# A change to a kernel

A Trainium2 kernel in raw Bass. Each change is traced through the code before it is run; then its result is given, and at the end why.

## The inputs

From the reference program:

~~~python
kernel_name = 'mk_vit_tower_cls_d2_tok_img768_r4_31c7b2'
~~~

The reference program's inputs, by name, type and shape:

~~~text
x: float32 [32, 3, 128, 128]
cls_tok: float32 [1, 1, 192]
L0_tok_a1_n1g: float32 [147]
L0_tok_a1_n1b: float32 [147]
L0_tok_a1_kqvw: float32 [147, 192]
L0_tok_a1_kqvb: float32 [192]
L0_tok_a1_projw: float32 [64, 64]
L0_tok_a1_projb: float32 [64]
L0_tok_a1_n2g: float32 [64]
L0_tok_a1_n2b: float32 [64]
L0_tok_a1_w1: float32 [64, 64]
L0_tok_a1_b1: float32 [64]
L0_tok_a1_w2: float32 [64, 64]
L0_tok_a1_b2: float32 [64]
L0_tok_a1_w: float32 [32, 64]
L0_tok_a2_n1g: float32 [576]
L0_tok_a2_n1b: float32 [576]
L0_tok_a2_kqvw: float32 [576, 192]
L0_tok_a2_kqvb: float32 [192]
L0_tok_a2_projw: float32 [64, 64]
L0_tok_a2_projb: float32 [64]
L0_tok_a2_n2g: float32 [64]
L0_tok_a2_n2b: float32 [64]
L0_tok_a2_w1: float32 [64, 64]
L0_tok_a2_b1: float32 [64]
L0_tok_a2_w2: float32 [64, 64]
L0_tok_a2_b2: float32 [64]
L0_tok_a2_w: float32 [32, 64]
L0_tok_proj_w: float32 [576, 192]
L0_tok_proj_b: float32 [192]
L0_attn_QW_w: float32 [192, 192]
L0_attn_QW_b: float32 [192]
L0_attn_KW_w: float32 [192, 192]
L0_attn_KW_b: float32 [192]
L0_attn_VW_w: float32 [192, 192]
L0_attn_VW_b: float32 [192]
L0_attn_OW_w: float32 [192, 192]
L0_attn_OW_b: float32 [192]
L0_ffn_ln1_g: float32 [192]
L0_ffn_ln1_b: float32 [192]
L0_ffn_qkv_w: float32 [576, 192]
L0_ffn_proj_w: float32 [192, 192]
L0_ffn_proj_b: float32 [192]
L0_ffn_ln2_g: float32 [192]
L0_ffn_ln2_b: float32 [192]
L0_ffn_gate_w: float32 [8, 192]
L0_ffn_gate_b: float32 [8]
L0_ffn_w1: float32 [8, 768, 192]
L0_ffn_b1: float32 [8, 768]
L0_ffn_w2: float32 [8, 192, 768]
L0_ffn_b2: float32 [8, 192]
L1_attn_A_w1: float32 [192, 384]
L1_attn_A_b1: float32 [384]
L1_attn_A_w2: float32 [384, 16]
L1_attn_A_b2: float32 [16]
L1_attn_B_w1: float32 [192, 384]
L1_attn_B_b1: float32 [384]
L1_attn_B_w2: float32 [384, 16]
L1_attn_B_b2: float32 [16]
L1_attn_C_w1: float32 [192, 384]
L1_attn_C_b1: float32 [384]
L1_attn_C_w2: float32 [384, 16]
L1_attn_C_b2: float32 [16]
L1_attn_d_w1: float32 [192, 192]
L1_attn_d_b1: float32 [192]
L1_attn_d_w2: float32 [192, 192]
L1_attn_d_b2: float32 [192]
L1_attn_D_param: float32 [192]
L1_attn_log_dt: float32 [192]
L1_ffn_Wg: float32 [8, 192]
L1_ffn_bg: float32 [8]
L1_ffn_W1: float32 [8, 469, 192]
L1_ffn_W2: float32 [8, 469, 192]
L1_ffn_W3: float32 [8, 192, 469]
~~~

## The kernel

This version passes the check below. Parts that the changes do not touch are left out, as marked.

~~~python
from contextlib import ExitStack
import concourse.bass as bass
from concourse import mybir
from concourse.alu_op_type import AluOpType as ALU
ACT = mybir.ActivationFunctionType
F32 = mybir.dt.float32
I32, U32 = mybir.dt.int32, mybir.dt.uint32
AX_X = mybir.AxisListType.X
PARTS = 128
BANK = 512
IMAGES, CHANNELS, SIDE = 32, 3, 128
EMB, FEATS = 64, 32
# ... lines 13 to 18 left out
def wait(eng, sem, n):
    if not isinstance(n, int) or n > 0:
        eng.wait_ge(sem, n)
class Stage:
    def __init__(self, nc, ctx, name):
        self.nc, self.ctx, self.name = nc, ctx, name
    def sbuf(self, name, shape, dtype=F32):
        return self.ctx.enter_context(self.nc.sbuf_tensor(f"{self.name}_{name}", shape, dtype))
    def psum(self):
        return self.ctx.enter_context(self.nc.psum_tensor(f"{self.name}_psum", [PARTS, 8 * BANK], F32))
    def sem(self, name):
        return self.nc.alloc_semaphore(name=f"{self.name}_{name}")
# ... lines 31 to 35 left out
class Later:
    KT = [(0, 128), (128, 128), (256, 128), (384, 128), (512, 65)]
    TAPS, DIM_IN = 9, 576
    def __init__(self, nc, ctx, src, w, pw, pb):
        self.nc, self.src, self.w, self.pw, self.pb = nc, src, w, pw, pb
        st = Stage(nc, ctx, "a2w")
# ... lines 42 to 58 left out
        self.s_clear, self.s_w, self.s_raw, self.s_brow, self.s_gain, self.s_turn, self.s_wt, self.s_feat = (
            st.sem(n) for n in ("clear", "w", "raw", "brow", "gain", "turn", "wt", "feat"))
        self.s_x = [st.sem(f"x{p}") for p in range(2)]
# ... lines 62 to 172 left out
def patches(nc, name, image, rows_c, dst, w, later):
    quads, tiles, steps = 2, 8, IMAGES
    KERN, MAIN, REM, SLOT = 147, 126, 21, 32
# ... lines 176 to 181 left out
    with ExitStack() as ctx:
        st = Stage(nc, ctx, name)
        ps = st.psum()
# ... lines 185 to 197 left out
        stats = st.sbuf("stats", [PARTS, tiles, 6])
# ... lines 199 to 207 left out
        s = {n: st.sem(n) for n in names}
# ... lines 209 to 215 left out
        def statistics(dve, i, p):
            wait(dve, s["aggr"], tiles * i)
            dve.wait_ge(s["x_in%d" % p], twice(16 * IN_DMAS, i, p))
            for j in range(tiles):
                nc.vector.bn_stats(stats[:, j, :], window(p, j)).then_inc(s["stat"], 1)
        def aggregate(dve, i):
# ... lines 222 to 224 left out
            for j in range(tiles):
                nc.vector.bn_aggr(mv[:, j, :], stats[:, j, :]).then_inc(s["aggr"], 1)
# ... lines 227 to 253 left out
        with ExitStack() as ctx2:
            s2 = Stage(nc, ctx2, name + "_prep")
            s_w, s_v, s_id, s_small, s_clear, s_mask, s_raw, s_gain, s_mean, s_wide, s_kq, s_kqs, s_feat, s_wb, s_b1, s_row, s_gb, s_pad = (
                s2.sem(n) for n in ("w", "v", "id", "small", "clear", "mask", "raw", "gain", "mean", "wide", "kq", "kqs", "feat", "wb", "b1", "row", "gb", "pad"))
# ... lines 258 to 267 left out
            sel = s2.sbuf("sel", [1, PARTS])
# ... lines 269 to 277 left out
            block = ctx2.enter_context(nc.Block())
            NG, NW, NV = 2, 13, 10
            @block.sync
            def _(sp):
                ctx2.enter_context(nc.allow_non_contiguous_dma(reason="columns of a few hundred gains and biases"))
# ... lines 283 to 306 left out
            def _(act):
                copy(act, 0, 0)
                act.wait_ge(s["edge"], 1)
                for end in (0, SIDE + 2):
                    act.dma_start(dram(rows_c, end * LINE, [(IMG, IMAGES), (1, 2 * LINE)]), zeros[:]).then_inc(s_pad, 16)
                copy(act, 1, 1)
                act.wait_ge(s_pad, 32)
                for i in range(EARLY):
                    act.wait_ge(s["edge"], i + 2)
                    load(act, i, i)
# ... lines 317 to 344 left out
            def _(dve):
# ... lines 346 to 355 left out
                nc.vector.memset(sel[:], 0.0)
# ... lines 357 to 361 left out
                nc.vector.memset(sel[:].rearrange("p (r c) -> p r c", c=SLOT)[:, :, 0:1], 1.0).then_inc(s_wide, 1)
# ... lines 363 to 399 left out
            def _(pe):
# ... lines 401 to 410 left out
                nc.tensor.matmul(rem, sel[:], kqvb[:], start=False, stop=False)
                nc.tensor.matmul(rem[:, 2 * EMB:3 * EMB], sel[:], pbrow[:], start=False, stop=False).then_inc(s_raw, 1)
# ... lines 413 to 454 left out
        def bank(b, n=BANK):
# ... lines 456 to 473 left out
        block = ctx.enter_context(nc.Block())
# ... lines 475 to 509 left out
        def _(pool):
            def body(t, p):
                l = t - 3
                if live(t) and not (isinstance(t, int) and t == 0):
                    scale(pool, t, p)
                if live(l):
                    wait(pool, s["norm2"], l)
                    inverse_root(pool, l, "aggr2", "eps2", "rstd2", mv2, rstd2)
                    pool.wait_ge(s["y"], l + 1)
                    wait(pool, s["fin"], l)
                    nc.gpsimd.tensor_tensor(yb[:], y[:], spread(b2[:], 1, tiles), ALU.add).then_inc(s["yb"], 1)
                if isinstance(t, int) and t == 4:
                    later.clear(pool)
            schedule(pool, body, 3)
        @block.vector
        def _(dve):
# ... lines 526 to 542 left out
            def attend(i, p):
# ... lines 544 to 556 left out
                for j in range(tiles):
                    nc.vector.bn_stats(stats2[:, j, :], y[:, j, :]).then_inc(s["stat2"], 1)
# ... lines 559 to 778 left out
DIM, SEQ, HALF = 192, 65, 96
TOKENS = IMAGES * SEQ
TILE, NTILE = 104, 20
def tokens(nc, later, dst, h0, cls, rows, known, ahead):
# ... lines 783 to 789 left out
    with ExitStack() as ctx:
        st = Stage(nc, ctx, "a2")
        ps = st.psum()
# ... lines 793 to 797 left out
        stats = st.sbuf("stats", [PARTS, tiles, 2, 6])
# ... lines 799 to 821 left out
        s = {n: st.sem(n) for n in names}
        PIECES, PER = 5, NTILE // 5
        needs = [(TILE * PER * (q + 1) + 2 * SEQ - 1) // (2 * SEQ) for q in range(PIECES)]
        def bank(b, n=BANK):
# ... lines 826 to 834 left out
        block = ctx.enter_context(nc.Block())
# ... lines 836 to 922 left out
        def _(dve):
            def statistics(i):
                wait(dve, s["aggr"], tiles * i)
                dve.wait_ge(later.s_x[i % 2], 16 * IN_DMAS * (i // 2 + 1))
                for j in range(tiles):
                    for h in range(2):
                        last = nc.vector.bn_stats(stats[:, j, h, :], X[i % 2][:, j, 288 * h:288 * h + 288])
                    last.then_inc(s["stat"], 1)
            def aggregate(i):
# ... lines 932 to 935 left out
                for j in range(tiles):
                    nc.vector.bn_aggr(mv[i % 2][:, j, :], stats[:, j, :, :].rearrange("p a b -> p (a b)")).then_inc(s["aggr"], 1)
# ... lines 938 to 971 left out
            def statistics_y(i):
                dve.wait_ge(s["y"], i + 1)
                wait(dve, s["aggr2"], tiles * i)
                for j in range(tiles):
                    nc.vector.bn_stats(stats2[:, j, :], y[:, j, :]).then_inc(s["stat2"], 1)
# ... lines 977 to 1003 left out
            def rows_known(q):
                dve.wait_ge(s[f"rows{q}"], 16)
                for i in range(PER * q, PER * q + PER):
                    nc.vector.bn_stats(known[:, i, :], rows[:, i, :]).then_inc(s["known"], 1)
# ... lines 1008 to 1258 left out
def moments(nc, dve, stats, tmp, s, base):
    a = [stats[:, :, n] for n in range(6)]
# ... lines 1261 to 1269 left out
HEADS = 12
class AttentionWeights:
    def __init__(self, nc, ctx, name, w, second):
        st = Stage(nc, ctx, name)
# ... lines 1274 to 1278 left out
        self.s_w = st.sem("w")
# ... lines 1280 to 1302 left out
def attention(nc, name, raw, rows, known, stats, w, wts, second, fetch=None, ahead=None):
    HG = 6
    with ExitStack() as ctx:
        st = Stage(nc, ctx, name)
        ident = st.sbuf("ident", [PARTS, PARTS])
        WO = st.sbuf("WO", [HALF + 1, 2, DIM])
# ... lines 1309 to 1313 left out
        oT = st.sbuf("oT", [HALF + 1, 2, TOKENS])
        v = st.sbuf("v", [SEQ, IMAGES, DIM])
        with ExitStack() as ctx2:
            s2 = Stage(nc, ctx2, name + "_prep")
            ps = s2.psum()
# ... lines 1319 to 1326 left out
            s_w, s_mask, s_own, s_t, s_ts, s_c, s_g, s_qk, s_e, s_f, s_v, s_vs = (
                s2.sem(n) for n in ("w", "mask", "own", "t", "ts", "c", "g", "qk", "e", "f", "v", "vs"))
# ... lines 1329 to 1331 left out
            block = ctx2.enter_context(nc.Block())
# ... lines 1333 to 1339 left out
            def _(sp):
                sp.dma_start(WO[HALF:HALF + 1, 1, :], dram(w["b"]["o"], 0, [(DIM, 1), (1, DIM)])).then_inc(s_w, 16)
                sp.dma_start(rawo[:], dram(*wts.weight("o", 0), [(DIM, HALF), (HALF * DIM, 2), (1, DIM)])).then_inc(s_w, 16)
                if fetch:
                    fetch(sp)
            @block.gpsimd
            def _(pool):
                norm.constants(pool)
                nc.gpsimd.memset(mask[:], 1.0).then_inc(s_mask, 1)
                pool.wait_ge(s_mask, 1)
                nc.gpsimd.affine_select(out=mask[:], in_=mask[:], compare_op=ALU.is_ge, fill=0.0, base=0,
                                        pattern=[[-16, HG]], channel_multiplier=1).then_inc(s_mask, 1)
                pool.wait_ge(s_mask, 2)
                nc.gpsimd.affine_select(out=mask[:], in_=mask[:], compare_op=ALU.is_ge, fill=0.0, base=15,
                                        pattern=[[16, HG]], channel_multiplier=-1).then_inc(s_mask, 1)
                norm.roots(pool)
                pool.wait_ge(norm.root, len(norm.PIECES) * (2 if second else 1))
                nc.gpsimd.memset(oT[HALF:HALF + 1, :, :], 1.0)
                pool.wait_ge(s_own, 2)
                for c in range(NCH):
                    pool.wait_ge(s_e, 3 * (c + 1))
                    pool.wait_ge(s_f, 3 * (c + 1))
                    at = slice(COLS * c, COLS * c + COLS)
                    for e in range(2):
                        nc.gpsimd.tensor_scalar(kown[:, :, e, at], kT[:, :, at], own[:, e:e + 1], None, ALU.mult)
# ... lines 1365 to 1431 left out
            def _(act):
# ... lines 1433 to 1440 left out
                    nc.scalar.copy(W[p0:p0 + EMB, 1, 0:4 * PARTS].rearrange("p (b c) -> p b c", c=PARTS), turned[0:EMB, :, 1, :]).then_inc(s_ts, 1)
                act.wait_ge(s_t, 2)
                tail = ps[:, (WB + 2) * BANK:(WB + 2) * BANK + PARTS].rearrange("p (k c) -> p k c", k=2)
                nc.scalar.copy(W[:, 0, 4 * PARTS:], tail[:, 0, :]).then_inc(s_ts, 1)
                for p0 in (0, EMB):
                    nc.scalar.copy(W[p0:p0 + EMB, 1, 4 * PARTS:], tail[0:EMB, 1, :]).then_inc(s_ts, 1)
                act.wait_ge(s_t, 3)
                nc.scalar.copy(WO[0:HALF, :, :].rearrange("p k (e c) -> p k e c", e=2),
                               ps[0:HALF, (WB + 3) * BANK:(WB + 3) * BANK + 384].rearrange("p (k e c) -> p k e c", k=2, e=2)).then_inc(s_ts, 1)
                if second:
                    act.wait_ge(s_t, 4)
                    for kb in range(2):
                        nc.scalar.activation(W[:, kb, :], W[:, kb, :], ACT.Identity, scale=g[:, kb:kb + 1]).then_inc(s_g, 1)
                    nc.scalar.copy(bq[:], ps[:, 0:3]).then_inc(s_g, 1)
                    nc.scalar.copy(vb[:], ps[0:SEQ, 3 * BANK:3 * BANK + DIM]).then_inc(s_g, 1)
                def last_keys(c):
                    for b in range(3):
                        act.wait_ge(s_qk, 3 * c + b + 1)
                        nc.scalar.activation(kept(kT[32 * b:32 * b + 32, 1, COLS * c:COLS * c + COLS], b), made(b)[HALF:PARTS], ACT.Identity,
                                             bias=bq[HALF:PARTS, b:b + 1]).then_inc(s_f, 1)
                norm.copy(act, last_keys)
            @block.vector
            def _(dve):
                def owners():
                    dve.wait_ge(s_mask, 3)
                    for e in range(2):
                        nc.vector.reduce_sum(own[:, e:e + 1], mask[:, e::2], axis=AX_X).then_inc(s_own, 1)
                norm.normalise(dve, owners)
                wts.arrived(dve)
                if second:
                    dve.wait_ge(s_g, 4)
                for c in range(NCH):
                    for b, to in enumerate((qT[:, 0], qT[:, 1], kT[:, 0])):
                        dve.wait_ge(s_qk, 3 * c + b + 1)
                        nc.vector.tensor_scalar(kept(to[:, COLS * c:COLS * c + COLS], b), made(b)[0:HALF], bq[0:HALF, b:b + 1], None, ALU.add).then_inc(s_e, 1)
                    if second:
                        norm.keep(dve, norm.PER * c, norm.PER * (c + 1))
                for n in range(IMAGES // 4):
                    dve.wait_ge(s_v, 2 * (n + 1))
                    for h in range(2):
                        bank = 2 * (n % 4) + h
                        nc.vector.tensor_tensor(v[:, 4 * n + h:4 * n + 4:2, :], ps[0:SEQ, bank * BANK:bank * BANK + 2 * DIM].rearrange("p (x c) -> p x c", x=2),
                                                spread(vb[:], 1, 2), ALU.add).then_inc(s_vs, 1)
        with ExitStack() as ctx2:
            s2 = Stage(nc, ctx2, name + "_images")
            ps = s2.psum()
            PAIRS, MAIN, SLOTS = IMAGES // 2, SEQ - 1, HEADS
            LATE = IMAGES * SLOTS // PARTS
            mx = s2.sbuf("mx", [PARTS, SLOTS])
            sums = s2.sbuf("sums", [PARTS, SLOTS])
            rs = [s2.sbuf(f"rs{p}", [PARTS, SLOTS]) for p in range(2)]
            S = [s2.sbuf(f"S{p}", [PARTS, SLOTS, SEQ]) for p in range(2)]
            E = [s2.sbuf(f"E{p}", [PARTS, SLOTS, SEQ]) for p in range(2)]
            P = [s2.sbuf(f"P{p}", [PARTS, SLOTS, SEQ]) for p in range(2)]
            pT = [s2.sbuf(f"pT{p}", [SEQ, SLOTS, 2, SEQ]) for p in range(2)]
            odd = s2.sbuf("odd", [HALF, 2, 2, SEQ])
            lateq = s2.sbuf("lateq", [HALF, 2, IMAGES, HG])
            lateS = s2.sbuf("lateS", [SEQ, IMAGES * SLOTS])
            lmx, lsum, lrs = (s2.sbuf(n, [PARTS, LATE]) for n in ("lmx", "lsum", "lrs"))
# ... lines 1500 to 1507 stand in the diff
            bR = ps[:, 7 * BANK:7 * BANK + LATE * SEQ].rearrange("p (b k) -> p b k", k=SEQ)
            block = ctx2.enter_context(nc.Block())
            if ahead:
                @block.sync
                def _(sp):
                    ahead(sp)
            @block.gpsimd
            def _(pool):
                for t in range(PAIRS + 3):
                    n, m = t - 2, t - 3
                    if 0 <= m < PAIRS:
                        pool.wait_ge(s["lT"], 1)
                        wait(pool, s["av"], m - 1)
                        nc.gpsimd.tensor_copy(pT[m % 2][:, :, :, MAIN], lateP[:, 2 * m * SLOTS:2 * (m + 1) * SLOTS].rearrange("p (n s) -> p s n", n=2)).then_inc(s["late"], 1)
                    if 0 <= n < PAIRS:
                        pool.wait_ge(s["rs"], n + 1)
                        wait(pool, s["pt"], 3 * (n - 1))
                        nc.gpsimd.tensor_tensor(P[n % 2][:], E[n % 2][:], spread(rs[n % 2][:], 2, SEQ), ALU.mult).then_inc(s["p"], 1)
            @block.vector
# ... lines 1527 to 1533 stand in the diff
                        wait(dve, s["rs"], n)
                        nc.vector.reduce_sum(sums[:], E[n % 2][:], axis=AX_X).then_inc(s["sum"], 1)
                        dve.wait_ge(s["sum"], n + 1)
                        wait(dve, s["p"], n - 1)
                        nc.vector.reciprocal(rs[n % 2][:], sums[:]).then_inc(s["rs"], 1)
                    if 0 <= m < PAIRS:
                        dve.wait_ge(s["odd"], m + 1)
# ... lines 1541 to 1546 stand in the diff
                        dve.wait_ge(s["mx"], t + 1)
                        wait(dve, s["exp"], t - 1)
                        nc.vector.tensor_tensor(S[t % 2][:].rearrange("p (j x) k -> p j x k", j=3), bS,
                                                spread(mx[:].rearrange("p (j x) -> p j x", j=3), 3, SEQ), ALU.subtract).then_inc(s["sub"], 1)
                    if t == 1:
                        dve.wait_ge(s["lrow"], 1)
                        nc.vector.reduce_max(lmx[:], bR, axis=AX_X).then_inc(s["lmx"], 1)
                        dve.wait_ge(s["lmx"], 1)
                        nc.vector.tensor_tensor(lS[:], bR, spread(lmx[:], 2, SEQ), ALU.subtract).then_inc(s["lsub"], 1)
                    if t == 2:
                        dve.wait_ge(s["lexp"], 1)
                        nc.vector.reduce_sum(lsum[:], lE[:], axis=AX_X).then_inc(s["lsum"], 1)
                        dve.wait_ge(s["lsum"], 1)
                        nc.vector.reciprocal(lrs[:], lsum[:]).then_inc(s["lrs"], 1)
                        dve.wait_ge(s["lrs"], 1)
                        nc.vector.tensor_tensor(lE[:], lE[:], spread(lrs[:], 2, SEQ), ALU.mult).then_inc(s["lp"], 1)
            @block.scalar
            def _(act):
                for t in range(PAIRS + 4):
                    n, m = t - 3, t - 4
                    if 0 <= n < PAIRS:
                        wait(act, s["av"], n - 1)
                        for b in range(3):
                            act.wait_ge(s["pt"], 3 * n + b + 1)
                            nc.scalar.copy(pT[n % 2][:, 4 * b:4 * b + 4, :, 0:MAIN],
                                           ps[0:SEQ, (3 + b) * BANK:(4 + b) * BANK].rearrange("p (s n q) -> p s n q", n=2, q=MAIN)).then_inc(s["pts"], 1)
                    if 0 <= m < PAIRS:
                        act.wait_ge(s["av"], m + 1)
                        wait(act, s["sel"], m)
                        nc.scalar.activation(odd[:], bA[:, :, :, 1, :], ACT.Copy, scale=own[:, 1:2]).then_inc(s["odd"], 1)
                    if t < PAIRS:
                        act.wait_ge(s["sub"], t + 1)
                        wait(act, s["p"], t - 1)
                        wait(act, s["sum"], t - 1)
                        nc.scalar.activation(E[t % 2][:], S[t % 2][:], ACT.Exp, scale=0.25).then_inc(s["exp"], 1)
                    if t == 0:
                        act.wait_ge(s["lsc"], 1)
                        nc.scalar.copy(lateS[:], bL).then_inc(s["lcol"], 1)
                    if t == 1:
                        act.wait_ge(s["lsub"], 1)
                        nc.scalar.activation(lE[:], lS[:], ACT.Exp, scale=0.25).then_inc(s["lexp"], 1)
                    if t == 2:
                        act.wait_ge(s["lback"], 1)
# ... lines 1590 to 1595 stand in the diff
                        wait(pe, s["sub"], t)
                        for g in range(2):
                            for i in range(2):
                                at = SEQ * (2 * t + i)
                                for j in range(3):
                                    c = j * BANK + 2 * SEQ * g
                                    last = nc.tensor.matmul(ps[MAIN * i:MAIN * i + MAIN, c:c + 2 * SEQ].rearrange("p (e k) -> p e k", e=2),
                                                            qT[32 * j:32 * j + 32, g, at:at + MAIN], kown[32 * j:32 * j + 32, g, :, at:at + SEQ],
                                                            start=True, stop=True)
                        last.then_inc(s["sc"], 1)
                    if t == 0:
                        pe.wait_ge(s["lq"], 1)
                        for i in range(IMAGES):
                            for g in range(2):
                                last = nc.tensor.matmul(bL.rearrange("p (i j g e) -> p i g j e", i=IMAGES, j=3, g=2)[:, i, g, :, :], kT[:, g, SEQ * i:SEQ * i + SEQ],
                                                        lateq[:, g, i, :].rearrange("p (j e) -> p j e", j=3), start=True, stop=True)
                        last.then_inc(s["lsc"], 1)
                    if t == 1:
                        pe.wait_ge(s["lcol"], 1)
                        for b in range(LATE):
                            last = nc.tensor.transpose(bR[:, b, :], lateS[:, PARTS * b:PARTS * b + PARTS], ident[0:SEQ, 0:SEQ])
                        last.then_inc(s["lrow"], 1)
                    if t == 2:
                        pe.wait_ge(s["lp"], 1)
                        for b in range(LATE):
                            last = nc.tensor.transpose(bL[:, PARTS * b:PARTS * b + PARTS], lE[:, b, :], ident[:])
                        last.then_inc(s["lback"], 1)
                    if 0 <= n < PAIRS:
                        pe.wait_ge(s["p"], n + 1)
                        for b in range(3):
                            wait(pe, s["pts"], 3 * (n - 1) + b + 1 if n else 0)
                            for x in range(4):
                                last = nc.tensor.transpose(ps[0:SEQ, (3 + b) * BANK + PARTS * x:(3 + b) * BANK + PARTS * x + PARTS], P[n % 2][:, 4 * b + x, :], ident[:])
                            last.then_inc(s["pt"], 1)
                    if 0 <= m < PAIRS:
# ... lines 1631 to 1665 stand in the diff
    PER = 4
    COPIES = 2 * (NTILE // PER)
    PIECES = [(0, 4), (4, 12), (12, 20)]
    def __init__(self, nc, st, ps, src, rows, xT, ident, xn, affine=None, raw=None, known=None, halves=True):
        self.nc, self.ps, self.src, self.rows, self.xT, self.ident, self.xn = nc, ps, src, rows, xT, ident, xn
        self.affine, self.raw = affine, raw
        self.known, self.halves = known, halves
        self.stats = st.sbuf("norm_stats", [TILE, NTILE, 6]) if known is None else None
        self.tmp = st.sbuf("norm_tmp", [TILE, 4, NTILE])
        self.rstd1 = st.sbuf("norm_rstd1", [TILE, NTILE]) if raw is not None else None
        self.rstd = st.sbuf("norm_rstd", [TILE, NTILE])
        self.mhalf = st.sbuf("norm_mhalf", [TILE, NTILE])
        self.gb = st.sbuf("norm_gb", [HALF, 2, 2])
        self.loaded, self.gains, self.ident_done, self.consts, self.stat, self.moment, self.root, self.normed, self.in_psum, self.turned = (
            st.sem("norm_" + n) for n in ("loaded", "gains", "ident", "consts", "stat", "moment", "root", "normed", "in_psum", "turned"))
    def load(self, sp):
        if self.src is not None:
            sp.dma_start(self.rows[:], dram(self.src, 0, [(DIM, TILE), (TILE * DIM, NTILE), (1, DIM)])).then_inc(self.loaded, 16)
        if self.affine:
            with self.nc.allow_non_contiguous_dma(reason="columns of the norm's gain and bias"):
                for n in range(2):
                    for kb in range(2):
                        sp.dma_start(self.gb[:, n, kb:kb + 1], dram(self.affine[n], HALF * kb, [(1, HALF), (1, 1)])).then_inc(self.gains, 16)
    def constants(self, pool):
        make_identity(self.nc, pool, self.ident, self.ident_done)
        self.nc.gpsimd.memset(self.mhalf[:], -0.5).then_inc(self.consts, 1)
    def ones(self, act, other=None):
        act.wait_ge(self.consts, 1)
        for to in (self.xT if self.halves else None, other):
            if to is not None:
                self.nc.scalar.mul(to[HALF:HALF + 1, :, :].rearrange("p a c -> p (a c)"), self.mhalf[HALF:HALF + 1, 0:1].broadcast_to([1, 2 * TOKENS]), -2.0)
    def roots(self, pool):
        pool.wait_ge(self.consts, 1)
        pool.wait_ge(self.moment, 7 if self.raw is None else 8)
        for n, out in ((2, self.rstd),) if self.raw is None else ((3, self.rstd), (2, self.rstd1)):
            for a, b in self.PIECES:
                self.nc.gpsimd.tensor_tensor(out[:, a:b], self.tmp[:, n, a:b], self.mhalf[:, a:b], ALU.pow).then_inc(self.root, 1)
    def normalise(self, dve, meanwhile=None):
        nc, tmp = self.nc, self.tmp
        frm = self.rows if self.raw is None else self.raw
        if self.src is not None:
            dve.wait_ge(self.loaded, 16)
        stats = self.known
        if stats is None:
            stats = self.stats
            for i in range(NTILE):
                nc.vector.bn_stats(stats[:, i, :], frm[:, i, :]).then_inc(self.stat, 1)
            dve.wait_ge(self.stat, NTILE)
        moments(nc, dve, stats[:], [tmp[:, n, :] for n in range(3)], self.moment, 0)
        if self.raw is not None:
            dve.wait_ge(self.moment, 7)
            nc.vector.tensor_scalar(tmp[:, 3, :], tmp[:, 2, :], 1.0 + EPS, -EPS, ALU.mult, ALU.add).then_inc(self.moment, 1)
        if meanwhile:
            meanwhile()
        for n, (a, b) in enumerate(self.PIECES):
            dve.wait_ge(self.root, n + 1)
            for i in range(a, b):
                nc.vector.tensor_scalar(self.xn[:, i, :], frm[:, i, :], tmp[:, 0, i:i + 1], self.rstd[:, i:i + 1], ALU.subtract, ALU.mult).then_inc(self.normed, 1)
    def keep(self, dve, a, b):
# ... lines 1725 to 1766 left out
def state_space(nc, name, rows, known, stats, gains, bandc, w, fetch):
# ... lines 1768 to 1781 left out
    with ExitStack() as ctx:
        st = Stage(nc, ctx, name)
# ... lines 1784 to 1790 left out
        s_rep = st.sem("rep")
        with ExitStack() as ctx2:
            s2 = Stage(nc, ctx2, name + "_mlp")
# ... lines 1794 to 1809 left out
            ps = s2.psum()
            norm = NormedColumns(nc, s2, ps, None, rows, xT, ident, xn, known=known)
            s_w, s_l1, s_act, s_l2, s_e2, s_sc, s_dt, s_c, s_edge, s_one, s_dtr, s_sel, s_exp, s_cl, s_ln, s_gain, s_skip = (
                s2.sem(n) for n in ("w", "l1", "act", "l2", "e2", "sc", "dt", "c", "edge", "one", "dtr", "sel", "exp", "cl", "ln", "gain", "skip"))
            block = ctx2.enter_context(nc.Block())
# ... lines 1815 to 1817 left out
            def _(sp):
                ctx2.enter_context(nc.allow_non_contiguous_dma(reason="columns of biases"))
# ... lines 1820 to 1852 left out
            def _(pool):
                norm.constants(pool)
                norm.roots(pool)
                pool.wait_ge(norm.normed, NTILE)
                nc.gpsimd.memset(EW[0:HALF, :, :], 0.0).then_inc(s_one, 1)
                pool.wait_ge(s_one, 1)
                for kb in range(2):
                    hot = EW[0:HALF, NCH // 2 * kb:NCH // 2 * (kb + 1), :].rearrange("p j (n r) -> p j n r", r=8)
                    nc.gpsimd.affine_select(out=hot, in_=hot, compare_op=ALU.not_equal, fill=-1.0, base=0,
                                            pattern=[[-8, NCH // 2], [0, STATE], [-1, 8]], channel_multiplier=1).then_inc(s_one, 1)
                nc.gpsimd.memset(G[:].rearrange("p k (i c) -> p k i c", c=SPAN)[:, :, :, 0:1], 0.0).then_inc(s_edge, 1)
                nc.gpsimd.memset(ST[0:HALF].rearrange("p k (i c) -> p k i c", c=SPAN)[:, :, :, 0:1], OFF).then_inc(s_edge, 1)
                nc.gpsimd.memset(ST[HALF:HALF + STATE].rearrange("p k (i c) -> p k i c", c=SPAN)[:, :, :, 0:1], 0.0).then_inc(s_edge, 1)
                nc.gpsimd.memset(BC[:].rearrange("p (i c) -> p i c", c=SPAN)[:, :, 0:1], 0.0).then_inc(s_edge, 1)
# ... lines 1867 to 1972 left out
        with ExitStack() as ctx2:
            s2 = Stage(nc, ctx2, name + "_scan")
            ps = s2.psum()
# ... lines 1976 to 1980 left out
            s_gr = [s2.sem(f"gr{p}") for p in range(NEWEST)]
            s_e, s_coef, s_x, s_scan, s_prod, s_acc, s_ev, s_lay, s_ld = (
                s2.sem(n) for n in ("e", "coef", "x", "scan", "prod", "acc", "ev", "lay", "ld"))
# ... lines 1984 to 1988 left out
            block = ctx2.enter_context(nc.Block())
            @block.sync
            def _(sp):
                def lay_out(e):
                    h, q = divmod(e, NCH // 4)
                    sp.wait_ge(s_ev, e + 1)
                    for g in range(4):
                        at = 4 * SEQ * (4 * h + g)
                        sp.dma_start(yT[32 * (q % 3):32 * (q % 3) + 32, q // 3, at:at + 4 * SEQ], yS[32 * g:32 * g + 32, e, :]).then_inc(s_lay, 16)
                for n in range(UNITS):
                    h, j, _ = unit(n)
                    wait(sp, s_x, n - NEWEST + 1)
                    sp.sem_inc(s_ld, 1)
                    sp.dma_start(grep[n % NEWEST][:], dram(gains, 8 * j * COLS + HCOLS * h, [(0, STATE), (COLS, 8), (1, HCOLS)])).then_inc(s_gr[n % NEWEST], 16)
                    if n % 4 == 1 and n >= 9:
                        lay_out((n - 9) // 4)
                for e in range(UNITS // 4 - 2, UNITS // 4):
                    lay_out(e)
                sp.wait_ge(s_lay, 16 * UNITS)
            @block.gpsimd
            def _(pool):
                pool.wait_ge(s_rep, 32)
                for n in range(UNITS):
                    _, _, cols = unit(n)
                    pool.wait_ge(s_scan, n + 1)
                    wait(pool, s_acc, n - 1)
                    nc.gpsimd.tensor_tensor(prod[n % 2][:], S[n % 2][:], crep[:, cols], ALU.mult).then_inc(s_prod, 1)
            @block.vector
            def _(dve):
                dve.wait_ge(s_rep, 32)
                def inputs(n):
                    _, _, cols = unit(n)
                    dve.wait_ge(s_gr[n % NEWEST], 16 * (n // NEWEST + 1))
                    wait(dve, s_scan, n - 1)
                    nc.vector.tensor_tensor(X[n % 2][:], grep[n % NEWEST][:], brep[:, cols], ALU.mult).then_inc(s_x, 1)
                inputs(0)
                for n in range(UNITS):
                    dve.wait_ge(s_coef, n + 1)
                    dve.wait_ge(s_x, n + 1)
                    wait(dve, s_prod, n - 1)
                    nc.vector.tensor_tensor_scan(S[n % 2][:], X[n % 2][:], E[n % 2], 0.0, ALU.add, ALU.mult).then_inc(s_scan, 1)
                    if n + 1 < UNITS:
                        inputs(n + 1)
            @block.scalar
            def _(act):
                def evacuate(e):
                    act.wait_ge(s_acc, 4 * (e + 1))
                    nc.scalar.copy(yS[:, e, :].rearrange("p (i c) -> p i c", c=SEQ), tokens(Y[e % 2])).then_inc(s_ev, 1)
                for n in range(UNITS):
                    act.wait_ge(s_e, n + 1)
                    nc.scalar.activation(E[n % 2], E[n % 2], ACT.Exp).then_inc(s_coef, 1)
                    if n % 4 == 2 and n >= 6:
                        evacuate((n - 6) // 4)
                evacuate(UNITS // 4 - 1)
# ... lines 2043 to 2064 left out
        with ExitStack() as ctx2:
            s2 = Stage(nc, ctx2, name + "_last")
            ps = s2.psum()
            s_t, s_res = s2.sem("t"), s2.sem("res")
            block = ctx2.enter_context(nc.Block())
            @block.tensor
            def _(pe):
                for i in range(NTILE):
                    wait(pe, s_res, i - 7)
                    for kb in range(2):
                        c = (i % 8) * BANK + HALF * kb
                        last = nc.tensor.transpose(ps[0:TILE, c:c + HALF], yT[:, kb, TILE * i:TILE * i + TILE], ident[0:HALF, 0:HALF])
                    last.then_inc(s_t, 1)
            @block.vector
            def _(dve):
                for i in range(NTILE):
                    dve.wait_ge(s_t, i + 1)
                    nc.vector.tensor_tensor(rows[:, i, :], ps[0:TILE, (i % 8) * BANK:(i % 8) * BANK + DIM], rows[:, i, :], ALU.add).then_inc(s_res, 1)
                    if i >= 1:
                        dve.wait_ge(s_res, i)
                        nc.vector.bn_stats(stats[:, i - 1, :], rows[:, i - 1, :])
                dve.wait_ge(s_res, NTILE)
                nc.vector.bn_stats(stats[:, NTILE - 1, :], rows[:, NTILE - 1, :])
EXPERTS = 8
class RawExperts:
    def __init__(self, nc, ctx, name, w, gated, depth):
        st = Stage(nc, ctx, name)
# ... lines 2092 to 2094 left out
        self.whole, self.left = self.hidden // PARTS, self.hidden % PARTS
        nft = self.whole + (1 if self.left else 0)
        self.first = [st.sbuf(f"first{p}", [PARTS, self.parts, nft, DIM]) for p in range(depth)]
        self.second = [st.sbuf(f"second{p}", [HALF, 2, self.hidden]) for p in range(depth)]
        self.s_in = [st.sem(f"in{p}") for p in range(depth)]
        self.ndma = self.parts * (2 if self.left else 1) + 1
    def load(self, eng, e):
        p, rest = e % self.depth, self.whole * PARTS
        for part in range(self.parts):
            frm = self.w["w1"][part]
            eng.dma_start(self.first[p][:, part, 0:self.whole, :],
                          dram(frm, e * (self.hidden * DIM), [(DIM, PARTS), (PARTS * DIM, self.whole), (1, DIM)])).then_inc(self.s_in[p], 16)
            if self.left:
                eng.dma_start(self.first[p][0:self.left, part, self.whole, :], dram(frm, e * (self.hidden * DIM) + rest * DIM, [(DIM, self.left), (1, DIM)])).then_inc(self.s_in[p], 16)
# ... lines 2109 to 2111 left out
def experts(nc, name, rows, base, h_out, known, stats, xs, ys, w, gated, early):
# ... lines 2113 to 2122 left out
    with ExitStack() as ctx:
        st = Stage(nc, ctx, name)
# ... lines 2125 to 2135 left out
        with ExitStack() as ctx2:
            s2 = Stage(nc, ctx2, name + "_route")
            xT = s2.sbuf("xT", [TILE, 2, TOKENS])
            xn = s2.sbuf("xn", [TILE, NTILE, DIM])
            ps = s2.psum()
# ... lines 2141 to 2180 left out
            s_g, s_keep, s_zero, s_gt, s_gts, s_lg, s_cst, s_v, s_oh, s_rank, s_slot, s_exp, s_inv, s_up = (
                s2.sem(n) for n in ("g", "keep", "zero", "gt", "gts", "lg", "cst", "v", "oh", "rank", "slot", "exp", "inv", "up"))
            parts1 = 2 if gated else 1
            s_b, s_t, s_e, s_gate = s2.sem("b"), s2.sem("t"), s2.sem("e"), s2.sem("gate")
            whole = hidden // PARTS
            left = hidden - whole * PARTS
# ... lines 2187 to 2196 left out
            block = ctx2.enter_context(nc.Block())
# ... lines 2198 to 2223 left out
            def _(pool):
                norm.constants(pool)
                nc.gpsimd.iota(order_i[:], pattern=[[-1, EXPERTS]], base=EXPERTS, channel_multiplier=0)
                nc.gpsimd.iota(thr_i[:], pattern=[[PARTS, NTH]], base=0, channel_multiplier=0)
                nc.gpsimd.iota(lane_i[:], pattern=[[1, PARTS]], base=0, channel_multiplier=0)
                nc.gpsimd.iota(tile_i[:], pattern=[[1, ntiles]], base=0, channel_multiplier=0)
                for k in range(slots):
                    nc.gpsimd.iota(token_i[k][:], pattern=[[TILE, NTILE]], base=1 + ROWS * k, channel_multiplier=1)
                nc.gpsimd.iota(tn_i[:], pattern=[[1, ntiles]], base=0, channel_multiplier=0).then_inc(s_cst, 1)
                pool.wait_ge(s_cst, 1)
                nc.gpsimd.memset(upper[:], 1.0).then_inc(s_up, 1)
                nc.gpsimd.memset(ones[:], 1.0)
                pool.wait_ge(s_up, 1)
                nc.gpsimd.affine_select(out=upper[:], in_=upper[:], compare_op=ALU.is_gt, fill=0.0, base=0,
                                        pattern=[[1, TILE]], channel_multiplier=-1).then_inc(s_up, 1)
                nc.gpsimd.memset(zeros[:], 0.0).then_inc(s_zero, 1)
                norm.roots(pool)
# ... lines 2241 to 2380 left out
            def _(act):
                def body(e):
                    for n, (kind, a, kb, ts) in enumerate(jobs):
                        act.wait_ge(s_t, njobs * e + n + 1)
                        b = (3 + n % nbanks) * BANK
                        if kind == 1:
                            c0 = a * hidden + ts[0][0]
                            k = sum(x[1] for x in ts)
# ... lines 2389 to 2410 left out
        with ExitStack() as ctx2:
            s2 = Stage(nc, ctx2, name + "_tiles")
            ps = s2.psum()
# ... lines 2414 to 2422 left out
            s_in = [s2.sem(f"in{p}") for p in range(RING)]
            s_mine = [s2.sem(f"mine{p}") for p in range(RING)]
            s_out = [s2.sem(f"out{p}") for p in range(2)]
            s_gb, s_xt, s_xts, s_xu, s_l1, s_g1, s_g2, s_gt, s_gts, s_l2, s_y = (
                s2.sem(n) for n in ("gb", "xt", "xts", "xu", "l1", "g1", "g2", "gt", "gts", "l2", "y"))
# ... lines 2428 to 2454 left out
            block = ctx2.enter_context(nc.Block())
            if not gated:
                @block.sync
                def _(sp):
                    with nc.allow_non_contiguous_dma(reason="columns of the norm's gain and bias"):
                        for n, m in enumerate(("lng", "lnb")):
                            sp.dma_start(gb[:, n, 0:1], dram(w[m], 0, [(1, PARTS), (1, 1)])).then_inc(s_gb, 16)
                            sp.dma_start(gb[0:EMB, n, 1:2], dram(w[m], PARTS, [(1, EMB), (1, 1)])).then_inc(s_gb, 16)
                    def body(t, n):
                        if live(t):
                            wait(sp, s_g1, 2 * (t - RING + 1))
                            e = expert(sp, t)
                            sp.dma_start(mine[n][:], W1[:, bass.ds(e, 1), :].rearrange("p a c -> p (a c)")).then_inc(s_mine[n], 16)
                    schedule(sp, body)
            else:
                @block.sync
                def _(sp):
                    def body(t, n):
                        if live(t):
                            wait(sp, s_l1, 2 * (t - RING + 1))
                            e = expert(sp, t)
                            sp.dma_start(mine[n][:], W1r[:, bass.ds(e, 1), :].rearrange("p a c -> p (a c)")).then_inc(s_mine[n], 16)
                    schedule(sp, body)
# ... lines 2478 to 2659 left out
        with ExitStack() as ctx2:
            s2 = Stage(nc, ctx2, name + "_sum")
# ... lines 2662 to 2664 left out
            s_ga = [[s2.sem(f"ga{k}{i}") for i in range(PIECES)] for k in range(slots)]
            s_v = s2.sem("v")
            block = ctx2.enter_context(nc.Block())
            @block.sync
            def _(sp):
                for q in range(PIECES):
                    for k in range(slots):
                        sp.dma_start(Yg[k][:, per * q:per * q + per, :],
                                     dram(ys, (ROWS * k + 1 + TILE * per * q) * DIM, [(DIM, TILE), (TILE * DIM, per), (1, DIM)])).then_inc(s_ga[k][q], 16)
            @block.vector
            def _(dve):
                n = 0
                for q in range(PIECES):
                    for k in range(slots):
                        dve.wait_ge(s_ga[k][q], 16)
                        wait(dve, s_v, n)
                        for i in range(per * q, per * q + per):
                            nc.vector.scalar_tensor_tensor(rows[:, i, :], Yg[k][:, i, :], score[k][:, i:i + 1], rows[:, i, :], ALU.mult, ALU.add).then_inc(s_v, 1)
                            n += 1
                    dve.wait_ge(s_v, n)
                    for i in range(per * q, per * q + per):
                        nc.vector.bn_stats(stats[:, i, :], rows[:, i, :])
def tower(nc, a, out):
# ... lines 2688 to 2708 left out
    with nc.sbuf_tensor("stats_a", [TILE, NTILE, 6], F32) as stats_a, nc.sbuf_tensor("stats_b", [TILE, NTILE, 6], F32) as stats_b, \
            nc.sbuf_tensor("h_b", [TILE, NTILE, DIM], F32) as h_b:
        with nc.sbuf_tensor("h_a", [TILE, NTILE, DIM], F32) as h_a, nc.cleanup_on_exit(), ExitStack() as ctx:
# ... lines 2712 to 2716 left out
            with nc.cleanup_on_exit(), ExitStack() as ctx2:
                atw = AttentionWeights(nc, ctx2, "atw", first, False)
                with nc.cleanup_on_exit(), ExitStack() as ctx3:
# ... lines 2720 to 2730 left out
        with nc.cleanup_on_exit(), ExitStack() as ctx:
# ... lines 2732 to 2749 left out
~~~

## The check

Each version is built for the chip and then run in the instruction-level simulator with its race detector on. The run must end, and the outputs must be finite and agree with the reference within bounds. A version can fail by a data race, a semaphore race, a deadlock, NaN or inf, wrong values, a read of memory that it has not written, or a refusal by the build. The simulator fills memory that was never written with NaN and refuses most reads of bytes that still belong to an earlier tile.

## Change 1, to the kernel above

~~~diff
--- before.py
+++ after.py
@@ -1500,8 +1500,15 @@
             lS, lE = (s2.sbuf(n, [PARTS, LATE, SEQ]) for n in ("lS", "lE"))
             lateP = s2.sbuf("lateP", [SEQ, IMAGES * SLOTS])
             names = ("sc", "mx", "sub", "exp", "sum", "rs", "p", "pt", "pts", "late", "av", "odd", "sel",
-                     "lq", "lsc", "lcol", "lrow", "lmx", "lsub", "lexp", "lsum", "lrs", "lp", "lback", "lT")
+                     "lq", "lsc", "lcol", "lrow", "lmx", "lsub", "lexp", "lsum", "lrs", "lp", "lback", "lT", "pr", "res")
             s = {n: s2.sem(n) for n in names}
+            OUT = BANK - DIM
+            def whole(t):
+                return [i for i in range(NTILE) if (TILE * (i + 1) - 1) // (2 * SEQ) == t - 5]
+            def added(t):
+                return sum(len(whole(x)) for x in range(t))
+            def projected(i):
+                return ps[0:TILE, (6 + i % 2) * BANK + OUT:(7 + i % 2) * BANK]
             bS = ps[:, 0:3 * BANK].rearrange("p (j c) -> p j c", j=3)[:, :, 0:4 * SEQ].rearrange("p j (x k) -> p j x k", k=SEQ)
             bA = ps[0:HALF, 6 * BANK:8 * BANK].rearrange("p (n c) -> p n c", n=2)[:, :, 0:4 * SEQ].rearrange("p n (g e q) -> p n g e q", g=2, e=2)
             bL = ps[0:SEQ, 6 * BANK:6 * BANK + IMAGES * SLOTS]
@@ -1527,7 +1534,7 @@
             def _(dve):
                 last = qT[:].rearrange("p g (i s) -> p g i s", s=SEQ)[:, :, :, MAIN]
                 nc.vector.tensor_tensor(lateq[:], spread(last, 3, HG), spread(spread(mask[:], 1, IMAGES), 1, 2), ALU.mult).then_inc(s["lq"], 1)
-                for t in range(PAIRS + 5):
+                for t in range(PAIRS + 6):
                     n, m = t - 2, t - 5
                     if 0 <= n < PAIRS:
                         dve.wait_ge(s["exp"], n + 1)
@@ -1541,6 +1548,12 @@
                         for i in range(2):
                             last = nc.vector.scalar_tensor_tensor(oT[0:HALF, :, SEQ * (2 * m + i):SEQ * (2 * m + i + 1)], bA[:, i, :, 0, :], own[:, 0:1], odd[:, i, :, :], ALU.mult, ALU.add)
                         last.then_inc(s["sel"], 1)
+                    for i in whole(t - 1):
+                        dve.wait_ge(s["pr"], i + 1)
+                        nc.vector.tensor_tensor(rows[:, i, :], projected(i), rows[:, i, :], ALU.add).then_inc(s["res"], 1)
+                    for i in whole(t - 1):
+                        dve.wait_ge(s["res"], i + 1)
+                        nc.vector.bn_stats(stats[:, i, :], rows[:, i, :])
                     if t < PAIRS:
                         dve.wait_ge(s["sc"], t + 1)
                         nc.vector.reduce_max(mx[:].rearrange("p (j x) -> p j x", j=3), bS, axis=AX_X).then_inc(s["mx"], 1)
@@ -1590,6 +1603,11 @@
                         nc.scalar.copy(lateP[:], bL).then_inc(s["lT"], 1)
             @block.tensor
             def _(pe):
+                def project(t):
+                    for i in whole(t):
+                        for kb in range(2):
+                            last = nc.tensor.matmul(projected(i), oT[0:HALF + kb, kb, TILE * i:TILE * i + TILE], WO[0:HALF + kb, kb, :], start=(kb == 0), stop=(kb == 1))
+                        last.then_inc(s["pr"], 1)
                 for t in range(PAIRS + 4):
                     n, m = t - 3, t - 4
                     if t < PAIRS:
@@ -1631,35 +1649,17 @@
                         pe.wait_ge(s["pts"], 3 * (m + 1))
                         pe.wait_ge(s["late"], m + 1)
                         wait(pe, s["sel"], m)
+                        wait(pe, s["res"], added(t))
+                        project(t)
                         for i in range(2):
                             for g in range(2):
                                 for j in range(3):
                                     last = nc.tensor.matmul(bA[32 * j:32 * j + 32, i, g, :, :], v[:, 2 * m + i, 32 * (3 * g + j):32 * (3 * g + j) + 32],
                                                             pT[m % 2][:, 4 * j + 2 * g:4 * j + 2 * g + 2, i, :], start=True, stop=True)
                         last.then_inc(s["av"], 1)
-        with ExitStack() as ctx2:
-            s2 = Stage(nc, ctx2, name + "_last")
-            ps = s2.psum()
-            s_pr, s_res = s2.sem("pr"), s2.sem("res")
-            block = ctx2.enter_context(nc.Block())
-            @block.tensor
-            def _(pe):
-                for i in range(NTILE):
-                    wait(pe, s_res, i - 7)
-                    for kb in range(2):
-                        last = nc.tensor.matmul(ps[0:TILE, (i % 8) * BANK:(i % 8) * BANK + DIM], oT[0:HALF + kb, kb, TILE * i:TILE * i + TILE],
-                                                WO[0:HALF + kb, kb, :], start=(kb == 0), stop=(kb == 1))
-                    last.then_inc(s_pr, 1)
-            @block.vector
-            def _(dve):
-                for i in range(NTILE):
-                    dve.wait_ge(s_pr, i + 1)
-                    nc.vector.tensor_tensor(rows[:, i, :], ps[0:TILE, (i % 8) * BANK:(i % 8) * BANK + DIM], rows[:, i, :], ALU.add).then_inc(s_res, 1)
-                    if i >= 1:
-                        dve.wait_ge(s_res, i)
-                        nc.vector.bn_stats(stats[:, i - 1, :], rows[:, i - 1, :])
-                dve.wait_ge(s_res, NTILE)
-                nc.vector.bn_stats(stats[:, NTILE - 1, :], rows[:, NTILE - 1, :])
+                pe.wait_ge(s["sel"], PAIRS)
+                pe.wait_ge(s["res"], added(PAIRS + 4))
+                project(PAIRS + 4)
 STATE = 16
 class NormedColumns:
     BANKS = 2
~~~

### Trace

1. The hunks, in order.
- Names: semaphores `pr` and `res` join the images stage. `OUT = 512 - 192 = 320`. `whole(t)` lists tiles, `added(t)` counts earlier ones, and `projected(i)` is columns 320:512 of bank 6 + i%2 on 104 partitions.
- DVE loop: range grows from PAIRS+5 to PAIRS+6.
- DVE body: after the `sel` section, adds of `projected(i)` into `rows`, then `bn_stats` into `stats`.
- PE: `project(t)` is defined, with two matmuls per tile and an increment of `pr`.
- PE body: a wait on `res` and `project(t)` before the value matmuls. After the loop come waits on `sel` and `res`, then `project(20)`. The `_last` stage with its PSUM, semaphores and block goes.

2. Are all tiles covered once? The pair is (104(i+1)-1)//130. For i = 0..19 this gives 0, 1, 2, 3, 3, 4, 5, 6, 7, 7, 8, 9, 10, 11, 11, 12, 13, 14, 15, 15. `whole(t)` takes pair t-5. So whole(5)=[0], whole(8)=[3,4], whole(13)=[9+1=10], whole(19)=[17], whole(20)=[18,19]. The PE loop ends at t=19 and the tail does t=20. DVE runs t up to 21 and uses whole(t-1), so it reaches whole(20). All 20 are covered, in ascending order on both engines, so `pr` reaches 20 and `res` reaches 20.

3. Is `oT` complete before `project(t)` reads it? At PE t, m = t-4 and `wait(pe, s["sel"], m)` asks for t-4, meaning pairs 0..t-5. At t=5: sel >= 1, pair 0, columns 0:130 are written; tile 0 reads 0:104. At t=8: sel >= 4, columns 0:520; tiles 3 and 4 read up to column 520, exactly the end. At t=19: sel >= 15, columns 0:1950; tile 17 reads 1768:1872. In the tail sel >= 16, columns 0:2080, and tile 19 ends at 2080. The increment sits on the second of two DVE instructions; the Trainium skill's PSUM page calls the VectorE queue strict FIFO and says engine-attached updates fire on completion. Row 96 of `oT` was set by `nc.gpsimd.memset(oT[HALF:HALF + 1...` in the preceding prep block, and `WO` there too; the old last block took both in the same way, across a block end. Closed.

4. Does the write of pair t-4 into `oT` run under `project(t)`? DVE writes it only after `odd` >= t-3, which follows `av` >= t-3, incremented after `project(t)` on PE. The columns are disjoint as well.

5. Do the PSUM bytes overlap? `bA` uses columns 0:260 of banks 6 and 7, and the projections 320:512. `bR` is 3*65 = 195 columns of bank 7. `bL` is 32*12 = 384 columns of bank 6, so 320:384 is shared with `projected` of even tiles. The last reader of `bL` is ACT's `lateP` copy, which increments `lT`; Pool waits `lT` before `late`, and PE waits `late` before the first projection at t=5. Ordered. Each projection stays within 2 KiB, so one bank.

6. Could DVE read `projected(i)` while PE writes `bA` in the same bank? Bytes differ, but the PSUM page of the Trainium skill makes bank × quadrant the unit of collision. After `pr` at PE t, the value matmuls into banks 6 and 7 follow with no wait. DVE handles whole(t) at its step t+1, where m = t-4, and first executes `dve.wait_ge(s["odd"], m + 1)`, i.e. t-3. That needs ACT's activation after `av` >= t-3, so those matmuls and the ACT read are finished. Concretely for tile 0: PE t=5 projects and then raises av to 2; DVE step 6 waits odd >= 2. The bank is quiet when the add reads it.

7. Could the next PE writes hit that read? At PE t+1 the wait is `added(t+1)`, all tiles through whole(t). At t=6 res >= 1; at t=9 res >= 5; at t=19 added(19) = 17, tiles 0..16; in the tail added(20) = 18. Each value is what DVE has produced by its step of the same number. ACT's next `odd` needs the next `av`, which comes after that wait, so no ACT read meets the DVE read either.

8. DVE step 21 has m = 16 and no `odd` wait. PE's tail has already waited sel >= 16, so every `bA` access is over. It writes tile 18 in bank 6 and tile 19 in bank 7; DVE may read bank 6 after pr >= 19 while PE writes bank 7. These are different banks. In two-tile rounds such as 3, 4 the parity differs too: banks 7, 6.

9. Does `project(t)` in turn collide with earlier readers of `bA`? `sel` >= t-4 shows DVE finished with pair t-5, and that instruction waited for `odd` t-4, so ACT had finished. The wait precedes `project(t)`. Closed.

10. Accumulation bits: kb=0 has start=True, kb=1 follows directly with start=False on the same output, and nothing clears bits between them. The later `bA` starts clear bits over the bank but not data, as the PSUM page says, and the projection's group has ended. The projection's own start clears bits of `bA`, whose groups are each a single finished matmul. Values stand.

11. Is there a cycle? PE t needs DVE step t up through the adds. DVE step t needs exp t-1 (ACT step t-2), p t-3 (Pool step t-2), odd t-4 (ACT step t-1, from PE t-1) and the `pr` of whole(t-1) (PE t-1). Nothing there needs PE t. DVE's `sc` wait for step t comes later and PE issued those scores before its own wait. In the tail: av 16 at PE t=19, odd 16 at ACT step 19, sel 16 at DVE step 20, res 18 in the same step, then tiles 18, 19 and DVE step 21. It ends.

12. `rows` and `stats`: the add reads one PSUM and one SBUF operand and writes SBUF, legal for DVE. `bn_stats` waits `res` >= i+1 from its own engine before reading. `res` and `pr` each have one in-order incrementer. The earlier readers of `rows` and `known` lie in the prep block. The body of `ahead` is left out, as is `fetch`; nothing printed shows either touching `rows` or `stats`.

13. Weighing: semaphore count is unchanged in total and PSUM use shrinks by a stage. The riskiest access is the DVE read of `projected(i)` in a bank PE still fills with values; it is closed by the `odd` wait before it and `wait(pe, s["res"], added(t))` after it. The forecast is that the check is met.

Verdict before the run: it passes the check (chance of passing: 91 in 100).

### Result

The version passed the check. It also gave the right result on a Trainium2 chip.

## Why change 1 passed

A near version failed with a data race:

~~~text
PsumBankConflict: PSUM bank conflict (core 0): Activation READ(at_images_psum) and the earlier PE WRITE(at_images_psum) both use PSUM bank 6, partitions 0-31, and nothing orders them: the earlier instruction is PE instruction #2963 and engine Activation is only synchronized with PE instructions through #2961.
Prior Instruction I-8300 :  PE Matmult out=[dt.float32@at_images_psum_set+3392:[[4096, 104], [1, 192]]] in=[dt.float32@at_WO_set+192:[[384, 97], [1, 192]], dt.float32@at_oT_set+2080:[[4160, 97], [1, 104]]] start_tensor_calc=False stop_tensor_calc=True tile_size=(128, 128) tile_position=(0, 0)  update:S[at_images_pr]++1
[cut]
~~~

From that version to this one (the hunks that bear on the fault; 4 others are left out):

~~~diff
--- before.py
+++ after.py
@@ -1602,5 +1604,10 @@
             @block.tensor
             def _(pe):
-                for t in range(PAIRS + 6):
+                def project(t):
+                    for i in whole(t):
+                        for kb in range(2):
+                            last = nc.tensor.matmul(projected(i), oT[0:HALF + kb, kb, TILE * i:TILE * i + TILE], WO[0:HALF + kb, kb, :], start=(kb == 0), stop=(kb == 1))
+                        last.then_inc(s["pr"], 1)
+                for t in range(PAIRS + 4):
                     n, m = t - 3, t - 4
                     if t < PAIRS:
@@ -1643,4 +1650,6 @@
                         pe.wait_ge(s["late"], m + 1)
                         wait(pe, s["sel"], m)
+                        wait(pe, s["res"], added(t))
+                        project(t)
                         for i in range(2):
                             for g in range(2):
@@ -1649,10 +1658,7 @@
                                                             pT[m % 2][:, 4 * j + 2 * g:4 * j + 2 * g + 2, i, :], start=True, stop=True)
                         last.then_inc(s["av"], 1)
-                    for i in whole(t):
-                        pe.wait_ge(s["sel"], t - 5)
-                        wait(pe, s["res"], i - 1)
-                        for kb in range(2):
-                            last = nc.tensor.matmul(projected(i), oT[0:HALF + kb, kb, TILE * i:TILE * i + TILE], WO[0:HALF + kb, kb, :], start=(kb == 0), stop=(kb == 1))
-                        last.then_inc(s["pr"], 1)
+                pe.wait_ge(s["sel"], PAIRS)
+                pe.wait_ge(s["res"], added(PAIRS + 4))
+                project(PAIRS + 4)
 STATE = 16
 class NormedColumns:
~~~

The fragile place is PSUM banks 6 and 7, where `projected(i)` (columns 320:512) shares a bank with `bA` (columns 0:260). The rule is bank × quadrant, not bytes; the Trainium skill's PSUM page states it and the message applies it.

In the near version the projections followed `last.then_inc(s["av"], 1)`. ACT's `act.wait_ge(s["av"], m + 1)` then released the read of `bA` while PE still projected. The message shows this. Output offset 3392 = 6·512 + 320 is bank 6, and `oT` offset 2080 with 97 partitions is kb=1 of tile 0, projected there at t=6. PE #2963 wrote and ACT was ordered only through #2961. Likely #2961 is the last value matmul, and the read is the `odd` activation of pair 2.

Here `project(t)` stands before the value matmuls, so `av` fires after it on PE, whose matmuls complete in program order. Earlier `bA` readers are closed by `wait(pe, s["sel"], m)`.

The DVE add is held on both sides. Its step first waits `odd`, so the value matmuls and the ACT read are over. PE then stops at `wait(pe, s["res"], added(t))` before touching the banks again. The last two tiles follow `pe.wait_ge(s["sel"], PAIRS)`.

The trace in hindsight. The forecast was right. Steps 6 and 7 decided it, with step 9 for earlier readers. Step 4's words "incremented after `project(t)` on PE" name the very order that the near version lacked, though it used them for `oT` and not for the bank. The recount holds: added(6) = 1, added(9) = 5, added(19) = 17, added(20) = 18.

The result settles the doubt left by step 12, which rested on the left-out bodies of `fetch` and `ahead`: no conflict on `rows` or `stats` was reported. The chip's right result was observed separately from the simulator's pass.

To carry over. To carry over, when new matmuls share a PSUM bank with data another engine reads, check that the semaphore releasing that reader is incremented after the new matmuls, or that PE has waited until that reader is finished before it issues them (as the tail does with `pe.wait_ge(s["sel"], PAIRS)`), and that each later PE write to the bank either is finished before the new results' reader starts (as the `odd` wait ensures for the value matmuls) or waits for that reader (as `wait(pe, s["res"], added(t))` does); disjoint columns do not help.
